# Finer attention stages (one per score matmul and per mix quarter) and a reordered global stage plan for a four-block fused layer kernel

A Trainium2 kernel in raw Bass, reviewed for correctness before it was run.

## The reference

~~~python
import numpy as np
import jax
import jax.numpy as jnp
def _softmax(x, axis=-1):
    return jax.nn.softmax(x, axis=axis)
def _gelu(x):
    return jax.nn.gelu(x, approximate=True)
def _silu(x):
    return jax.nn.silu(x)
def _sigmoid(x):
    return jax.nn.sigmoid(x)
def _layernorm(x, axis=-1, eps=1e-05):
    m = jnp.mean(x, axis=axis, keepdims=True)
    v = jnp.var(x, axis=axis, keepdims=True)
    return (x - m) / jnp.sqrt(v + eps)
def _scatter_add(tgt, idx, src, axis=0):
    return tgt.at[idx].add(src)
def _segment_sum(src, seg, n):
    return jax.ops.segment_sum(src, seg, n)
kernel_name = 'mk_hybrid_d1_jaxref_r8_4f498b'
def setup_inputs(seed: int=0):
    np.random.seed(seed)
    _w = jnp.asarray
    def _L0_attn_a_setup():
        import jax, jax.numpy as jnp
        import numpy as np
        B, T, C = (4, 256, 128)
        QH = 4
        D = C // QH
        EPS = 1e-05
        def _layernorm(x, g, b):
            mu = jnp.mean(x, axis=-1, keepdims=True)
            var = jnp.mean(jnp.square(x - mu), axis=-1, keepdims=True)
            return (x - mu) * jax.lax.rsqrt(var + EPS) * g + b
        key = jax.random.key(seed)
        k1, k2, k3 = jax.random.split(key, 3)
        residual = jax.random.normal(k1, (B, T, C), dtype=jnp.float32)
        w_fc = jax.random.normal(k2, (C, C), dtype=jnp.float32) * (1.0 / np.sqrt(C))
        w_proj = jax.random.normal(k3, (C, C), dtype=jnp.float32) * (1.0 / np.sqrt(C))
        ln_g = jnp.ones((C,), dtype=jnp.float32)
        ln_b = jnp.zeros((C,), dtype=jnp.float32)
        return {'residual': residual, 'w_fc': w_fc, 'w_proj': w_proj, 'ln_g': ln_g, 'ln_b': ln_b}
    _L0_attn_a_in = _L0_attn_a_setup()
    def _L0_attn_b_setup():
        import jax, jax.numpy as jnp
        import numpy as np
        B, S, H_HID, H = (4, 512, 128, 16)
        D = H_HID // H
        def _gated_deltanet(x, Wq, bq, Wk, bk, Wv, bv, Wbeta, bbeta, Wo, bo):
            batch, seq, _ = x.shape
            q = (x @ Wq + bq).reshape(batch, seq, H, D)
            k = (x @ Wk + bk).reshape(batch, seq, H, D)
            v = (x @ Wv + bv).reshape(batch, seq, H, D)
            k = k / (jnp.linalg.norm(k, axis=-1, keepdims=True) + 1e-06)
            beta = jax.nn.sigmoid(x @ Wbeta + bbeta)[..., None]
            q = jnp.transpose(q, (1, 0, 2, 3))
            k = jnp.transpose(k, (1, 0, 2, 3))
            v = jnp.transpose(v, (1, 0, 2, 3))
            beta = jnp.transpose(beta, (1, 0, 2, 3))
            def _step(Sm, inputs):
                q_t, k_t, v_t, beta_t = inputs
                Sk = jnp.einsum('bhde,bhe->bhd', Sm, k_t)
                delta = v_t - Sk
                Sm = Sm + beta_t[..., None] * jnp.einsum('bhd,bhe->bhde', delta, k_t)
                o_t = jnp.einsum('bhde,bhe->bhd', Sm, q_t)
                return (Sm, o_t)
            S0 = jnp.zeros((batch, H, D, D), dtype=x.dtype)
            _, outputs = jax.lax.scan(_step, S0, (q, k, v, beta))
            outputs = jnp.transpose(outputs, (1, 0, 2, 3)).reshape(batch, seq, H_HID)
            return outputs @ Wo + bo
        key = jax.random.key(seed)
        ks = jax.random.split(key, 12)
        sc = 1.0 / np.sqrt(H_HID)
        return {'x': jax.random.normal(ks[0], (B, S, H_HID), jnp.float32), 'Wq': jax.random.normal(ks[1], (H_HID, H_HID), jnp.float32) * sc, 'bq': jnp.zeros((H_HID,), jnp.float32), 'Wk': jax.random.normal(ks[2], (H_HID, H_HID), jnp.float32) * sc, 'bk': jnp.zeros((H_HID,), jnp.float32), 'Wv': jax.random.normal(ks[3], (H_HID, H_HID), jnp.float32) * sc, 'bv': jnp.zeros((H_HID,), jnp.float32), 'Wbeta': jax.random.normal(ks[4], (H_HID, H), jnp.float32) * sc, 'bbeta': jnp.zeros((H,), jnp.float32), 'Wo': jax.random.normal(ks[5], (H_HID, H_HID), jnp.float32) * sc, 'bo': jnp.zeros((H_HID,), jnp.float32)}
    _L0_attn_b_in = _L0_attn_b_setup()
    def _L0_ffn_setup():
        import jax, jax.numpy as jnp
        import numpy as np
        HIDDEN = 128
        NUM_EXPERTS = 8
        TOP_K = 2
        B, S = (2, 256)
        key = jax.random.key(seed)
        k1, k2, k3, k4, k5 = jax.random.split(key, 5)
        d, dff, E = (HIDDEN, 4 * HIDDEN, NUM_EXPERTS)
        x = jax.random.normal(k1, (B, S, d), dtype=jnp.float32)
        W1 = jax.random.normal(k2, (E, d, dff), dtype=jnp.float32) * (1.0 / np.sqrt(d))
        b1 = jax.random.normal(k3, (E, dff), dtype=jnp.float32) * 0.01
        W2 = jax.random.normal(k4, (E, dff, d), dtype=jnp.float32) * (1.0 / np.sqrt(dff))
        b2 = jax.random.normal(k5, (E, d), dtype=jnp.float32) * 0.01
        return {'x': x, 'W1': W1, 'b1': b1, 'W2': W2, 'b2': b2}
    _L0_ffn_in = _L0_ffn_setup()
    _d = {'L0_attn_a_residual': _L0_attn_a_in['residual'], 'L0_attn_a_w_fc': _L0_attn_a_in['w_fc'], 'L0_attn_a_w_proj': _L0_attn_a_in['w_proj'], 'L0_attn_a_ln_g': _L0_attn_a_in['ln_g'], 'L0_attn_a_ln_b': _L0_attn_a_in['ln_b'], 'L0_attn_b_Wq': _L0_attn_b_in['Wq'], 'L0_attn_b_bq': _L0_attn_b_in['bq'], 'L0_attn_b_Wk': _L0_attn_b_in['Wk'], 'L0_attn_b_bk': _L0_attn_b_in['bk'], 'L0_attn_b_Wv': _L0_attn_b_in['Wv'], 'L0_attn_b_bv': _L0_attn_b_in['bv'], 'L0_attn_b_Wbeta': _L0_attn_b_in['Wbeta'], 'L0_attn_b_bbeta': _L0_attn_b_in['bbeta'], 'L0_attn_b_Wo': _L0_attn_b_in['Wo'], 'L0_attn_b_bo': _L0_attn_b_in['bo'], 'L0_ffn_W1': _L0_ffn_in['W1'], 'L0_ffn_b1': _L0_ffn_in['b1'], 'L0_ffn_W2': _L0_ffn_in['W2'], 'L0_ffn_b2': _L0_ffn_in['b2']}
    _x0 = _d['L0_attn_a_residual']
    _d['L0_attn_a_residual'] = jax.random.normal(jax.random.fold_in(jax.random.key(seed), 1), (2, 1024, 128), dtype=_x0.dtype)
    del _x0
    return _d
def reference(L0_attn_a_residual, L0_attn_a_w_fc, L0_attn_a_w_proj, L0_attn_a_ln_g, L0_attn_a_ln_b, L0_attn_b_Wq, L0_attn_b_bq, L0_attn_b_Wk, L0_attn_b_bk, L0_attn_b_Wv, L0_attn_b_bv, L0_attn_b_Wbeta, L0_attn_b_bbeta, L0_attn_b_Wo, L0_attn_b_bo, L0_ffn_W1, L0_ffn_b1, L0_ffn_W2, L0_ffn_b2):
    def _L0_attn_a_ref(residual, w_fc, w_proj, ln_g, ln_b):
        import jax, jax.numpy as jnp
        import numpy as np
        B, T, C = (4, 256, 128)
        QH = 4
        D = C // QH
        EPS = 1e-05
        def _layernorm(x, g, b):
            mu = jnp.mean(x, axis=-1, keepdims=True)
            var = jnp.mean(jnp.square(x - mu), axis=-1, keepdims=True)
            return (x - mu) * jax.lax.rsqrt(var + EPS) * g + b
        Bx, Tx, Cx = residual.shape
        x = _layernorm(residual, ln_g, ln_b)
        q = x.reshape(Bx, Tx, QH, D).transpose(0, 2, 1, 3)
        k = w_fc.reshape(-1, D)
        v = w_proj.T.reshape(-1, D)
        scores = jnp.einsum('bhtd,sd->bhts', q, k)
        p = jnp.square(jax.nn.relu(scores))
        out = jnp.einsum('bhts,sd->bhtd', p, v)
        out = out.transpose(0, 2, 1, 3).reshape(Bx, Tx, Cx)
        return residual + out
    def _L0_attn_b_ref(x, Wq, bq, Wk, bk, Wv, bv, Wbeta, bbeta, Wo, bo):
        import jax, jax.numpy as jnp
        import numpy as np
        B, S, H_HID, H = (4, 512, 128, 16)
        D = H_HID // H
        def _gated_deltanet(x, Wq, bq, Wk, bk, Wv, bv, Wbeta, bbeta, Wo, bo):
            batch, seq, _ = x.shape
            q = (x @ Wq + bq).reshape(batch, seq, H, D)
            k = (x @ Wk + bk).reshape(batch, seq, H, D)
            v = (x @ Wv + bv).reshape(batch, seq, H, D)
            k = k / (jnp.linalg.norm(k, axis=-1, keepdims=True) + 1e-06)
            beta = jax.nn.sigmoid(x @ Wbeta + bbeta)[..., None]
            q = jnp.transpose(q, (1, 0, 2, 3))
            k = jnp.transpose(k, (1, 0, 2, 3))
            v = jnp.transpose(v, (1, 0, 2, 3))
            beta = jnp.transpose(beta, (1, 0, 2, 3))
            def _step(Sm, inputs):
                q_t, k_t, v_t, beta_t = inputs
                Sk = jnp.einsum('bhde,bhe->bhd', Sm, k_t)
                delta = v_t - Sk
                Sm = Sm + beta_t[..., None] * jnp.einsum('bhd,bhe->bhde', delta, k_t)
                o_t = jnp.einsum('bhde,bhe->bhd', Sm, q_t)
                return (Sm, o_t)
            S0 = jnp.zeros((batch, H, D, D), dtype=x.dtype)
            _, outputs = jax.lax.scan(_step, S0, (q, k, v, beta))
            outputs = jnp.transpose(outputs, (1, 0, 2, 3)).reshape(batch, seq, H_HID)
            return outputs @ Wo + bo
        return _gated_deltanet(x, Wq, bq, Wk, bk, Wv, bv, Wbeta, bbeta, Wo, bo)
    def _L0_ffn_ref(x, W1, b1, W2, b2):
        import jax, jax.numpy as jnp
        import numpy as np
        HIDDEN = 128
        NUM_EXPERTS = 8
        TOP_K = 2
        B, S = (2, 256)
        Bm, Sm, d = x.shape
        E = W1.shape[0]
        x_flat = x.reshape(-1, d)
        h = jnp.mod(x_flat[:, :TOP_K].sum(axis=1).astype(jnp.int32), E)
        sel = jnp.stack([h, jnp.mod(h + 1, E)], axis=1)
        def step(acc, params):
            e, W1e, b1e, W2e, b2e = params
            w = jnp.any(sel == e, axis=1).astype(x.dtype) / TOP_K
            y = jnp.maximum(x_flat @ W1e + b1e, 0.0) @ W2e + b2e
            return (acc + w[:, None] * y, None)
        init = jnp.zeros_like(x_flat)
        out_flat, _ = jax.lax.scan(step, init, (jnp.arange(E), W1, b1, W2, b2))
        return out_flat.reshape(Bm, Sm, d)
    x = L0_attn_a_residual
    x = x + _L0_attn_a_ref(_layernorm(x, axis=-1), L0_attn_a_w_fc, L0_attn_a_w_proj, L0_attn_a_ln_g, L0_attn_a_ln_b)
    x = x + _L0_ffn_ref(_layernorm(x, axis=-1), L0_ffn_W1, L0_ffn_b1, L0_ffn_W2, L0_ffn_b2)
    x = x + _L0_attn_b_ref(_layernorm(x, axis=-1), L0_attn_b_Wq, L0_attn_b_bq, L0_attn_b_Wk, L0_attn_b_bk, L0_attn_b_Wv, L0_attn_b_bv, L0_attn_b_Wbeta, L0_attn_b_bbeta, L0_attn_b_Wo, L0_attn_b_bo)
    x = x + _L0_ffn_ref(_layernorm(x, axis=-1), L0_ffn_W1, L0_ffn_b1, L0_ffn_W2, L0_ffn_b2)
    return x
_drawn_inputs = setup_inputs
def setup_inputs(seed=0):
    import zlib
    import numpy as np
    out = dict(_drawn_inputs(seed))
    spreads = {'L0_attn_a_ln_g': (1.0, 0.2),
     'L0_attn_a_ln_b': (0.0, 0.1),
     'L0_attn_b_bq': (0.0, 0.1),
     'L0_attn_b_bk': (0.0, 0.1),
     'L0_attn_b_bv': (0.0, 0.1),
     'L0_attn_b_bbeta': (0.0, 0.1),
     'L0_attn_b_bo': (0.0, 0.1)}
    factors = {'L0_ffn_b1': 8.0, 'L0_ffn_b2': 5.635}
    for name, (base, spread) in spreads.items():
        noise = np.random.default_rng([zlib.crc32(name.encode()), seed]).standard_normal(out[name].shape)
        drawn = base * np.exp(spread * noise) if base else spread * noise
        out[name] = jnp.asarray(drawn.astype(out[name].dtype))
    for name, factor in factors.items():
        out[name] = (out[name] * factor).astype(out[name].dtype)
    return out
~~~

## The kernel before

This version passed the check below.

Parts that the change does not touch are left out, as marked.

~~~python
from contextlib import ExitStack
import concourse.bass as bass
from concourse import mybir
ALU = mybir.AluOpType
ACT = mybir.ActivationFunctionType
F32 = mybir.dt.float32
AX_X = mybir.AxisListType.X
P = 128
C = 128
NB = 2
BLK = 8
QT_ = 4
NT = 2
NQ = NT * BLK // QT_
GB = P // NB
NE = 8
FF = 512
FC = FF // P
AH = 4
AD = C // AH
NM = 4
H = 16
D = C // H
R = 2 * D
PW = 3 * C + H
SEG = 16
EPS = 1e-5
ROUND = 2.0 ** 23
ROUND_S = 1.5 * 2.0 ** 23
Y_STAGES = ("bias2", "bias2ed", "project", "out", "outed")
def spread(own, other):
    s, other, n_other, filling = [], list(other), len(other), False
    for n, stage in enumerate(own):
        s.append(stage)
        filling = stage[0] in ("down", "mix") or filling and stage[0] not in ("weigh", "mixed")
        while n_other - len(other) < n_other * (n + 1) // len(own):
            if filling and other[0][0] in Y_STAGES:
                break
            s.append(other.pop(0))
            if s[-1][0] in ("bias2", "out"):
                s.append(other.pop(0))
    return s + other
def attend(q):
    s = []
    for h in range(AH):
        s.append(("score", q, h))
        if h:
            s.append(("mix", q, h - 1))
    return s + [("mix", q, AH - 1), ("mixed", q)]
def norm(what, q):
    return [("stats", what, q), ("norm", what, q)]
def turn_x(what, q):
    return [("turn", "x", what, q)]
def route(f):
    return [("route", f), ("turn", "w", f), ("bias2", f), ("bias2ed", f)]
def experts(units, more):
    s, before = [], []
    for unit in units:
        own = [("up", *unit, c) for c in range(FC)] + before
        before = [("down", *unit, i) for i in range(QT_)] + [("weigh", *unit)]
        s += spread(own, more.get(unit, []))
    return s + before
def passes(*fs):
    return [(f, e) for f in fs for e in range(NE)]
def project(q):
    return [("project", q, i) for i in range(QT_)] + [("lengths", q)]
def blocks(t, half):
    s = [("block", t, j, part) for j in range(half * QT_, (half + 1) * QT_) for part in range(4)]
    return s + [("block", t, BLK, 3)] * half
def transfers(t):
    return ([("turn", "P", t, n) for n in range(2)] + [("turn", "Q", t, n) for n in range(2)]
            + [("unfold", t, n) for n in range(2)] + [("add", t)])
def chain(t):
    return [("state", t, g) for g in range(GB if t == 0 else GB - 1)]
def turn_states(t):
    return [("turn", "S", t, n) for n in range(2)] + [("carry", 0)] * (t == 0)
def read(t, half):
    return [("read", t, j) for j in range(half * QT_, (half + 1) * QT_)]
def put_out(t, half):
    return [("turn", "O", t, half), ("out", t, half), ("outed", t, half)]
def mingle(*lists):
    at = [((n + 0.5) / len(l), k, n) for k, l in enumerate(lists) for n in range(len(l))]
    return [lists[k][n] for _, k, n in sorted(at)]
def plan():
    def taken(stages, n):
        out = stages[:n]
        del stages[:n]
        return out
    s = norm("Y", 0) + norm("Z", 0) + turn_x("Z", 0) + attend(0) + norm("F", 0) + turn_x("F", 0)
    s += experts(passes(0), {(0, 0): route(0), (0, 3): norm("Y", 1), (0, 4): norm("Z", 1), (0, 5): turn_x("Z", 1)})
    m = blocks(0, 0)
    a = attend(1)
    s += norm("D", 0) + taken(a, 1) + turn_x("D", 0) + project(0) + taken(a, 3) + [("keys", 0)]
    s += spread(a, taken(m, 5)) + norm("F", 1) + turn_x("F", 1)
    more = {(1, u): taken(m, 2) for u in range(NE)}
    more[1, 0] += route(1)
    more[1, 6] += norm("Y", 2)
    more[1, 7] += norm("Z", 2) + turn_x("Z", 2)
    s += experts(passes(1), more)
    m += blocks(0, 1)
    a = attend(2)
    s += norm("D", 1) + taken(a, 1) + turn_x("D", 1) + project(1) + taken(a, 3) + [("keys", 1)]
    s += spread(a, taken(m, 5)) + norm("F", 2) + turn_x("F", 2)
    more = {(2, u): taken(m, 2) for u in range(NE)}
    more[2, 0] += route(2)
    more[2, 5] += norm("Y", 3)
    more[2, 6] += norm("Z", 3) + turn_x("Z", 3) + transfers(0)
    c = chain(0)
    more[2, 7] += taken(c, 8)
    s += experts(passes(2), more)
    m += blocks(1, 0)
    a = attend(3)
    s += norm("D", 2) + taken(a, 1) + turn_x("D", 2) + project(2) + mingle(taken(a, 3), taken(c, 6)) + [("keys", 2)]
    s += spread(a, mingle(taken(m, 6), taken(c, 10))) + norm("F", 3) + turn_x("F", 3)
    more = {(3, u): mingle(taken(m, 3), taken(c, 8)) for u in range(5)}
    more[3, 0] += route(3)
    more[3, 5] = turn_states(0) + read(0, 0)[:2]
    more[3, 6] = read(0, 0)[2:] + put_out(0, 0)
    more[3, 7] = norm("F", 4) + turn_x("F", 4) + read(0, 1)[:2]
    more[4, 0] = route(4) + read(0, 1)[2:]
    more[4, 1] = norm("D", 3) + turn_x("D", 3) + project(3)
    m += blocks(1, 1)
    more[4, 2] = put_out(0, 1)
    more[4, 3] = [("keys", 3)] + taken(m, 2)
    for u in range(4, NE):
        more[4, u] = taken(m, 2)
    more[4, 7] = norm("F", 5) + turn_x("F", 5) + more[4, 7]
    for u in range(3):
        more[5, u] = taken(m, 2)
    more[5, 0] += route(5)
    more[5, 3] = taken(m, 99) + transfers(1)
    c = chain(1)
    for u in range(4, NE):
        more[5, u] = taken(c, 10)
    s += experts(passes(3, 4, 5), more)
    s += c + turn_states(1) + read(1, 0) + put_out(1, 0) + norm("F", 6) + turn_x("F", 6)
    more = {(6, 0): route(6) + read(1, 1), (6, 1): put_out(1, 1), (6, 5): norm("F", 7), (6, 6): turn_x("F", 7), (6, 7): route(7)}
    s += experts(passes(6, 7), more)
    return s
def layer_kernel(nc, residual, w_fc, w_proj, ln_g, ln_b, Wq, bq, Wk, bk, Wv, bv, Wbeta, bbeta, Wo, bo,
                 W1, b1, W2, b2, out):
    stages = plan()
    def order(*kinds):
        return {s: n for n, s in enumerate(x for x in stages if x[0] in kinds)}
    norm_no = order("norm")
    turn_no = order("turn")
    turns = 2 + len(turn_no)
    score_no = order("score")
    up_no = order("up")
    y_no = {}
    for s in stages:
        if s[0] == "mix" and s[2] == 0:
            y_no["mix", s[1]] = len(y_no)
        elif s[0] in ("bias2", "project", "out"):
            y_no[s] = len(y_no)
        elif s[0] == "down" and s[3] == 0:
            y_no["down", s[1], s[2]] = len(y_no)
    z_no, z = {}, 0
    for s in stages:
        if s[0] == "score":
            z_no[s] = z
            z += NM
        elif s[0] == "up":
            z_no[s] = z
            z += 1
    state_no, unfold_no, read_no = order("state"), order("unfold"), order("read")
    out_no = order("out")
    with ExitStack() as ctx:
        def sb(name, shape):
            return ctx.enter_context(nc.sbuf_tensor(name, [P, *shape], F32))
        def bank(name):
            return ctx.enter_context(nc.psum_tensor(name, [P, 512], F32))
        def sem(name):
            return ctx.enter_context(nc.semaphore(name))
        X = sb("X", [NB * BLK, C])
        w1 = sb("w1", [NE, FF])
        w2 = sb("w2", [NE, FC, C])
        b1_cols = sb("b1_cols", [NE * FC])
        b2_rows = sb("b2_rows", [C])
        table_k = sb("table_k", [NM, AH, P])
        table_v = sb("table_v", [NM, AD])
        gain = sb("gain", [1])
        shift = sb("shift", [1])
        w_in = sb("w_in", [PW])
        b_in = sb("b_in", [PW])
        w_out = sb("w_out", [C])
        b_out = sb("b_out", [C])
        ones = sb("ones", [P])
        ident = sb("ident", [P])
        numbers = sb("numbers", [NE])
        halves = sb("halves", [2 * P])
        stat = sb("stat", [2, QT_, 6])
        mv = sb("mv", [2, QT_, 2])
        var_eps = sb("var_eps", [2, QT_])
        rstd = sb("rstd", [2, QT_])
        YN = sb("YN", [4, QT_, C])
        zT = sb("zT", [2, QT_ * P])
        dT = sb("dT", [2, QT_ * P])
        xT = sb("xT", [2, QT_ * P])
        rt = sb("rt", [8, QT_])
        hit = sb("hit", [QT_, NE])
        wt = sb("wt", [4, QT_, NE])
        wT = sb("wT", [2, QT_ * P])
        hid = sb("hid", [2, 4, 512])
        qkvb = sb("qkvb", [BLK, PW])
        nkb = sb("nkb", [BLK, C])
        beta = sb("beta", [QT_, H])
        kn = sb("kn", [3, QT_, H])
        M = sb("M", [R, H, D])
        tmp = sb("tmp", [R, H, D])
        by_q = sb("by_q", [R, H, D])
        dl = sb("dl", [R, H])
        res = sb("res", [NB, BLK, R, H])
        pT = sb("pT", [D, P])
        qT = sb("qT", [D, P])
        first = sb("first", [NB, D])
        unfolded = sb("unfolded", [2, H, D, NB, SEG])
        ST = sb("ST", [D, P])
        S = sb("S", [D, H, D])
        O = sb("O", [BLK, H, D])
        early = M[:, :, :, :].rearrange("p r h e -> p (r h e)")
        wfc, wproj, b1_rows = (early[:, i * C:(i + 1) * C] for i in range(3))
        wfc4 = early[:, 3 * C:(3 + NM) * C].rearrange("p (m h d) -> p m h d", m=NM, h=AH)
        oT = pT
        TB = [bank(f"TB{i}") for i in range(2)]
        ZB = [bank(f"ZB{i}") for i in range(2)]
        YB = [bank(f"YB{i}") for i in range(2)]
        CB = ctx.enter_context(nc.psum_tensor("CB", [P, NB, GB, D], F32))
# ... lines 229 to 239 left out
        turn_full = sem("turn_full")
        turn_used = sem("turn_used")
        z_full = sem("z_full")
        z_used = sem("z_used")
        squared = sem("squared")
        y_full = sem("y_full")
        y_used = sem("y_used")
# ... lines 247 to 261 left out
        N_SMALL = 7
        def quad(t, q):
            return t[:, q * QT_:(q + 1) * QT_, :]
        def flat(ap):
            return ap.rearrange("p a b -> p (a b)")
        def x_dram(a, q, b):
            t, half = divmod(q, 2)
            return a[b].rearrange("(t g j) c -> t g j c", t=NT, j=BLK)[t, :, half * QT_:(half + 1) * QT_, :]
        def x_rows(q, b):
            return X[b * GB:(b + 1) * GB, q * QT_:(q + 1) * QT_, :]
        def turned(s):
            return 2 + turn_no[s] + 1
        block = ctx.enter_context(nc.Block())
        @block.sync
        def _(sp):
# ... lines 277 to 299 left out
            def unfold(t, seg):
                n = t * (GB // SEG) + seg
                if n >= 2:
                    was, part = divmod(n - 2, GB // SEG)
                    last = min((part + 1) * SEG, GB if was == 0 else GB - 1) - 1
                    sp.wait_ge(state_full, state_no["state", was, last] + 1)
                sp.wait_ge(turn_used, turned(("turn", "P", t, 1)))
                for h in range(H):
                    sp.dma_start(unfolded[h * D:(h + 1) * D, n % 2, h, :, :, :],
                                 pT[h:P:H, :, :].rearrange("x e (b g) -> x e b g", b=NB)
                                 [:, :, :, seg * SEG:(seg + 1) * SEG]).then_inc(unfold_in[n % 2], 16)
            sp.wait_ge(unfold_zeroed, 1)
            for s in stages:
                if s[0] == "unfold":
                    unfold(s[1], s[2])
                elif s[0] == "state" and s[2] in (SEG, 2 * SEG):
                    unfold(s[1], s[2] // SEG + 1)
            for q in range(NQ):
# ... lines 318 to 322 left out
        def _(pool):
# ... lines 324 to 329 left out
            pool.wait_ge(pool_consts, 2)
            pool.memset(table_k[:, :, :, :], 0.0)
            pool.memset(ones[:, :], 1.0)
            pool.iota(numbers[:, :], pattern=[[1, NE]], base=0, channel_multiplier=0,
                      allow_small_or_imprecise_dtypes=True)
            pool.memset(ST[:, :, 0:P:GB], 0.0).then_inc(pool_consts, 1)
            unfold_set = False
            for s in stages:
                if s[0] == "stats":
                    n = norm_no["norm", s[1], s[2]]
                    pool.wait_ge(var_ready, n + 1)
                    pool.tensor_scalar(var_eps[:, n % 2, :], mv[:, n % 2, :, 1], EPS, 1.0, ALU.add,
# ... lines 342 to 345 left out
                elif s[0] == "lengths":
                    pool.wait_ge(length2_ready, s[1] + 1)
                    pool.tensor_tensor(flat(kn[:, 1, :, :]), flat(kn[:, 0, :, :]), halves[:, P:P + QT_ * H],
                                       ALU.pow).then_inc(length_ready, 1)
                elif s[0] == "block" and s[3] == 3 and s[2] < BLK:
                    b, j = s[1:3]
                    n = b * BLK + j
# ... lines 353 to 355 left out
                    pool.tensor_tensor(by_q[:, :, :, :].rearrange("p r h e -> p r (h e)"),
                                       M[:, :, :, :].rearrange("p r h e -> p r (h e)"),
                                       qkvb[:, j, 0:C].rearrange("p (o c) -> p o c", o=1).to_broadcast([P, R, C]),
                                       ALU.mult).then_inc(by_q_ready, 1)
                if not unfold_set and s[0] == "up":
                    unfold_set = True
                    pool.memset(unfolded[:, :, :, :, :, :], 0.0).then_inc(unfold_zeroed, 1)
        @block.tensor
        def _(pe):
            fills = [0]
            def turn(parts, n):
                bank_ = TB[n % 2]
                if n >= 2:
                    pe.wait_ge(turn_used, n - 1)
                for at, ap, rows, cols in parts:
                    last = pe.transpose(bank_[0:rows, at:at + cols], ap, ident[0:cols, 0:cols])
                last.then_inc(turn_full, 1)
            def y_bank(key):
                n = y_no[key]
                if n >= 2:
                    pe.wait_ge(y_used, n - 1)
                return YB[n % 2]
            pe.wait_ge(ident_ready, 1)
            pe.wait_ge(consts_in, 16 * N_SMALL)
            pe.wait_ge(wfc4_ready, 1)
            turn([(m * P, flat(wfc4[:, m, :, :]), P, P) for m in range(NM)], 0)
            turn([(0, wproj, P, P), (P, b1_rows[0:NE * FC, :], P, NE * FC)], 1)
            pe.wait_ge(pool_consts, 3)
            unfolds = 0
            for s in stages:
                kind = s[0]
                if kind == "turn":
                    n = 2 + turn_no[s]
                    what = s[1]
                    if what == "x":
                        k = norm_no["norm", s[2], s[3]]
                        pe.wait_ge(norm_ready, k + 1)
                        turn([(i * P, YN[:, k % 4, i, :], P, P) for i in range(QT_)], n)
                    elif what == "w":
                        pe.wait_ge(route_ready, s[2] + 1)
                        turn([(i * P, wt[:, s[2] % 4, i, :], NE, P) for i in range(QT_)], n)
                    elif what == "P":
                        pe.wait_ge(m_ready, BLK * (s[2] + 1))
                        turn([(i * P, flat(M[:, D:R, :, 4 * s[3] + i]), P, P) for i in range(4)], n)
                    elif what == "Q":
                        pe.wait_ge(m_ready, BLK * (s[2] + 1))
                        turn([(i * P, flat(M[:, 4 * s[3] + i, :, :]), P, P) for i in range(4)], n)
                    elif what == "S":
                        pe.wait_ge(state_ready, GB if s[2] == 0 else 2 * GB)
                        turn([(i * P, ST[:, 4 * s[3] + i, :], P, P) for i in range(4)], n)
                    elif what == "O":
                        pe.wait_ge(o_ready, read_no["read", s[2], 4 * s[3] + 3] + 1)
                        turn([(i * P, O[:, 4 * s[3] + i, :, :].rearrange("p h d -> p (h d)"), P, P)
                              for i in range(4)], n)
                elif kind == "score":
                    q, h = s[1:]
                    pe.wait_ge(turn_used, turned(("turn", "x", "Z", q)))
                    for m in range(NM):
                        z = z_no[s] + m
                        if z >= 2:
                            pe.wait_ge(z_used, z - 1)
                        pe.matmul(ZB[z % 2][:, :], table_k[:, m, h, :], zT[:, q % 2, :], start=True,
                                  stop=True).then_inc(z_full, 1)
                elif kind == "mix":
                    q, h = s[1:]
                    k = score_no["score", q, h]
                    if h == 0:
                        y_bank(("mix", q))
                    yb = YB[y_no["mix", q] % 2]
                    pe.wait_ge(squared, NM * (k + 1))
                    for i in range(QT_):
                        for m in range(NM):
                            last = pe.matmul(yb[:, i * C + h * AD:i * C + (h + 1) * AD],
                                             hid[:, k % 2, m, i * P:(i + 1) * P], table_v[:, m, :],
                                             start=(m == 0), stop=(m == NM - 1))
                    if h == AH - 1:
                        last.then_inc(y_full, 1)
                elif kind == "bias2":
                    f = s[1]
                    pe.wait_ge(turn_used, turned(("turn", "w", f)))
                    yb = y_bank(s)
                    for i in range(QT_):
                        last = pe.matmul(yb[:, i * C:(i + 1) * C], wT[0:NE, f % 2, i * P:(i + 1) * P],
                                         b2_rows[0:NE, :], start=True, stop=True)
                    last.then_inc(y_full, 1)
                elif kind == "up":
                    f, e, c = s[1:]
                    if e == 0 and c == 0:
                        pe.wait_ge(ff_in, 16 * 2 * NE)
                        pe.wait_ge(turn_used, turned(("turn", "x", "F", f)))
                    z = z_no[s]
                    if z >= 2:
                        pe.wait_ge(z_used, z - 1)
                    pe.matmul(ZB[z % 2][:, :], w1[:, e, c * P:(c + 1) * P], xT[:, f % 2, :], start=True,
                              stop=True).then_inc(z_full, 1)
                elif kind == "down":
                    f, e, i = s[1:]
                    u = f * NE + e
                    if i == 0:
                        y_bank(("down", f, e))
                        pe.wait_ge(z_used, z_no["up", f, e, FC - 1] + 1)
                    yb = YB[y_no["down", f, e] % 2]
                    for c in range(FC):
                        last = pe.matmul(yb[:, i * C:(i + 1) * C], hid[:, u % 2, c, i * P:(i + 1) * P],
                                         w2[:, e, c, :], start=(c == 0), stop=(c == FC - 1))
                    if i == QT_ - 1:
                        last.then_inc(y_full, 1)
                elif kind == "project":
                    q, i = s[1:]
                    if i == 0:
                        pe.wait_ge(w_in_in, 16 * 9)
                        pe.wait_ge(turn_used, turned(("turn", "x", "D", q)))
                    pe.matmul(y_bank(s)[:, 0:PW], dT[:, q % 2, i * P:(i + 1) * P], w_in[:, :], start=True,
                              stop=True).then_inc(y_full, 1)
                elif kind == "add":
                    t = s[1]
                    pe.wait_ge(turn_used, turned(("turn", "Q", t, 1)))
                    if t:
                        pe.wait_ge(state_ready, GB)
                    for b in range(NB):
                        pe.matmul(CB[:, b, :, :], ident[:, :],
                                  qT[:, :, b * GB:(b + 1) * GB].rearrange("p d g -> p g d"),
                                  start=True, stop=True)
                elif kind == "state":
                    t, g = s[1:]
                    n = t * (GB // SEG) + g // SEG
                    if g % SEG == 0:
                        pe.wait_ge(unfold_in[n % 2], 16 * H * (n // 2 + 1))
                    if t or g:
                        pe.wait_ge(state_ready, t * (GB + 1) + g)
                    for b in range(NB):
                        last = pe.matmul(CB[:, b, g, :],
                                         unfolded[:, n % 2, :, :, b, g % SEG].rearrange("p h e -> p (h e)"),
                                         ST[:, :, b * GB + g], start=False, stop=True, skip_group_check=True)
                    last.then_inc(state_full, 1)
                elif kind == "out":
                    b, n = s[1:]
                    pe.wait_ge(turn_used, turned(("turn", "O", b, n)))
                    yb = y_bank(s)
                    for i in range(QT_):
                        pe.matmul(yb[:, i * C:(i + 1) * C], ones[0:1, :], b_out[0:1, :], start=True, stop=False)
                        last = pe.matmul(yb[:, i * C:(i + 1) * C], oT[:, n * QT_ + i, :], w_out[:, :],
                                         start=False, stop=True)
                    last.then_inc(y_full, 1)
        @block.scalar
        def _(act):
            act.wait_ge(pool_consts, 3)
            act.wait_ge(turn_full, 1)
            for h in range(AH):
                rows = slice(h * AD, (h + 1) * AD)
                last = act.activation(table_k[rows, :, h, :], TB[0][rows, :].rearrange("p (m c) -> p m c", m=NM),
                                      ACT.Copy)
            last.then_inc(turn_used, 1)
            act.wait_ge(turn_full, 2)
            act.activation(table_v[:, :, :], TB[1][:, 0:C].rearrange("p (m d) -> p m d", m=NM), ACT.Copy)
            act.activation(b1_cols[:, :], TB[1][:, P:P + NE * FC], ACT.Copy).then_inc(turn_used, 1)
            for s in stages:
                kind = s[0]
                if kind == "turn":
                    n = 2 + turn_no[s]
                    act.wait_ge(turn_full, n + 1)
                    tb = TB[n % 2]
                    four = tb[:, :].rearrange("p (i t) -> p i t", i=4)
                    what = s[1]
                    if what == "x" and s[2] == "Z":
                        act.wait_ge(consts_in, 16 * N_SMALL)
                        ins = act.activation(zT[:, s[3] % 2, :], tb[:, :], ACT.Identity, bias=shift[:, 0:1],
                                             scale=gain[:, 0:1])
                    elif what == "x" and s[2] == "F":
                        ins = act.activation(xT[:, s[3] % 2, :], tb[:, :], ACT.Copy)
                    elif what == "x":
                        ins = act.activation(dT[:, s[3] % 2, :], tb[:, :], ACT.Copy)
                    elif what == "w":
                        ins = act.activation(wT[0:NE, s[2] % 2, :], tb[0:NE, :], ACT.Copy)
                    elif what == "P":
                        ins = act.activation(pT[:, 4 * s[3]:4 * s[3] + 4, :], four, ACT.Copy)
                    elif what == "Q":
                        ins = act.activation(qT[:, 4 * s[3]:4 * s[3] + 4, :], four, ACT.Copy)
                    elif what == "S":
                        ins = act.activation(S[:, 4 * s[3]:4 * s[3] + 4, :, :],
                                             tb[:, :].rearrange("p (d h e) -> p d h e", d=4, h=H), ACT.Copy)
                    elif what == "O":
                        ins = act.activation(oT[:, 4 * s[3]:4 * s[3] + 4, :], four, ACT.Copy)
                    ins.then_inc(turn_used, 1)
                elif kind == "score":
                    k = score_no[s]
                    for m in range(NM + 1):
                        if m < NM:
                            z = z_no[s] + m
                            act.wait_ge(z_full, z + 1)
                            act.activation(hid[:, k % 2, m, :], ZB[z % 2][:, :], ACT.Relu).then_inc(z_used, 1)
                        if m:
                            act.wait_ge(z_used, z_no[s] + m)
                            act.activation(hid[:, k % 2, m - 1, :], hid[:, k % 2, m - 1, :], ACT.Square)\
                               .then_inc(squared, 1)
                elif kind == "up":
                    f, e, c = s[1:]
                    u = f * NE + e
                    z = z_no[s]
                    act.wait_ge(z_full, z + 1)
                    n = e * FC + c
                    act.activation(hid[:, u % 2, c, :], ZB[z % 2][:, :], ACT.Relu,
                                   bias=b1_cols[:, n:n + 1]).then_inc(z_used, 1)
                elif kind == "lengths":
                    q = s[1]
                    act.wait_ge(y_used, y_no["project", q, QT_ - 1] + 1)
                    if q:
                        act.wait_ge(keys_ready, q)
                    act.activation(beta[:, :, :], qkvb[:, (q % 2) * QT_:(q % 2 + 1) * QT_, 3 * C:PW], ACT.Sigmoid).then_inc(beta_ready, 1)
                elif kind == "state":
                    t, g = s[1:]
                    act.wait_ge(state_full, state_no[s] + 1)
                    to = ST[:, :, g + 1:P:GB].rearrange("p d b -> p b d") if g < GB - 1 else first[:, :, :]
                    act.activation(to, CB[:, :, g, :], ACT.Copy).then_inc(state_ready, 1)
                elif kind == "carry":
                    act.wait_ge(turn_full, 2 + turn_no["turn", "S", 0, 1] + 1)
                    act.wait_ge(state_ready, GB)
                    act.activation(ST[:, :, 0:P:GB].rearrange("p d b -> p b d"), first[:, :, :], ACT.Copy)\
                       .then_inc(state_ready, 1)
        @block.vector
        def _(dve):
            links = [0]
            def link(ins):
                links[0] += 1
                ins.then_inc(dve_done, 1)
                dve.wait_ge(dve_done, links[0])
            dve.wait_ge(consts_in, 16 * N_SMALL)
            for m in range(NM):
                last = dve.tensor_copy(wfc4[:, m, :, :], wfc[:, m * AD:(m + 1) * AD]
                                       .rearrange("p (o d) -> p o d", o=1).to_broadcast([P, AH, AD]))
            last.then_inc(wfc4_ready, 1)
            dve.wait_ge(pool_consts, 3)
            for s in stages:
                kind = s[0]
                if kind == "stats":
                    what, q = s[1:]
                    n = norm_no["norm", what, q]
                    if what == "Y":
                        dve.wait_ge(x_in[q], 16 * NB)
                    src = YN[:, norm_no["norm", "Y", q] % 4, :, :] if what == "Z" else quad(X, q % NQ)
                    for i in range(QT_):
                        last = dve.bn_stats(stat[:, n % 2, i, :], src[:, i, :])
                    link(last)
                    for i in range(QT_):
                        last = dve.bn_aggr(mv[:, n % 2, i, :], stat[:, n % 2, i, :])
                    last.then_inc(var_ready, 1)
                elif kind == "norm":
                    what, q = s[1:]
                    n = norm_no[s]
                    src = YN[:, norm_no["norm", "Y", q] % 4, :, :] if what == "Z" else quad(X, q % NQ)
                    dve.wait_ge(rstd_ready, n + 1)
                    old = [t for t in turn_no if t[1] == "x" and norm_no["norm", t[2], t[3]] == n - 4]
                    if old:
                        dve.wait_ge(turn_full, 2 + turn_no[old[0]] + 1)
                    for i in range(QT_):
                        last = dve.tensor_scalar(YN[:, n % 4, i, :], src[:, i, :], mv[:, n % 2, i, 0:1],
                                                 rstd[:, n % 2, i:i + 1], ALU.subtract, ALU.mult)
                    last.then_inc(norm_ready, 1)
                    dve.wait_ge(norm_ready, n + 1)
                    if what == "Y":
                        link(dve.tensor_tensor(flat(quad(X, q)), flat(quad(X, q)), flat(YN[:, n % 4, :, :]),
                                               ALU.add))
                elif kind in ("mixed", "bias2ed", "outed"):
                    if kind == "mixed":
                        y, q = y_no["mix", s[1]], s[1]
                    elif kind == "bias2ed":
                        y, q = y_no["bias2", s[1]], s[1] % NQ
# ... lines 623 to 627 left out
                    dve.wait_ge(y_used, y + 1)
                elif kind == "route":
                    f = s[1]
                    y = YN[:, norm_no["norm", "F", f] % 4, :, :]
                    sm, ab, rd, up_, fl, ng, t8, hh = (rt[:, i, :] for i in range(8))
                    link(dve.tensor_tensor(sm, y[:, :, 0], y[:, :, 1], ALU.add))
# ... lines 634 to 653 left out
                    if f >= 4:
                        dve.wait_ge(turn_full, 2 + turn_no["turn", "w", f - 4] + 1)
                    dve.tensor_tensor(w[:, :, 1:NE], hit[:, :, 1:NE], hit[:, :, 0:NE - 1], ALU.add)
                    dve.tensor_tensor(w[:, :, 0:1], hit[:, :, 0:1], hit[:, :, NE - 1:NE], ALU.add)\
                       .then_inc(route_ready, 1)
                    dve.wait_ge(route_ready, f + 1)
                elif kind == "weigh":
# ... lines 661 to 663 left out
                    for i in range(QT_):
                        xq = X[:, (f % NQ) * QT_ + i, :]
                        last = dve.scalar_tensor_tensor(out=xq, in0=YB[y % 2][:, i * C:(i + 1) * C],
                                                        scalar=wt[:, f % 4, i, e:e + 1], in1=xq, op0=ALU.mult,
                                                        op1=ALU.add)
                    last.then_inc(y_used, 1)
                    dve.wait_ge(y_used, y + 1)
                elif kind == "project":
                    q, i = s[1:]
                    y = y_no[s]
# ... lines 674 to 677 left out
                elif kind == "lengths":
# ... lines 679 to 685 left out
                    dve.wait_ge(length2_ready, q + 1)
                elif kind == "keys":
                    q = s[1]
                    js = slice((q % 2) * QT_, (q % 2 + 1) * QT_)
# ... lines 690 to 693 left out
                    def over_row(a):
                        return a.rearrange("p j (h o) -> p j h o", o=1).to_broadcast([P, QT_, H, D])
                    link(dve.tensor_tensor(k4, k4, over_row(kn[:, 2, :, :]), ALU.mult))
                    dve.wait_ge(beta_ready, q + 1)
# ... lines 698 to 701 left out
                elif kind == "block":
# ... lines 703 to 720 left out
                    elif part == 2:
                        if j == 0 and b:
                            dve.wait_ge(turn_full, 2 + turn_no["turn", "Q", b - 1, 1] + 1)
                        to = M if j == 0 else tmp
                        nkb_j = nkb[:, j, :].rearrange("p (o h e) -> p o h e", o=1, h=H).to_broadcast([P, R, H, D])
# ... lines 726 to 728 left out
                    else:
# ... lines 730 to 736 left out
                        if j == 0:
                            rows = M[:, D:R, :, :].rearrange("p r h e -> p (r h e)")
                            for e in range(D):
                                diag = rows[:, e * C + e:(e + 1) * C:D]
                                last = dve.tensor_scalar(diag, diag, 1.0, None, ALU.add)
                        elif j < BLK:
                            last = dve.tensor_tensor(m3, m3, t3, ALU.add)
                        if j < BLK:
                            last.then_inc(m_ready, 1)
                            dve.wait_ge(m_ready, n + 1)
                elif kind == "read":
                    b, j = s[1:]
                    if j == 0:
                        dve.wait_ge(turn_used, turned(("turn", "S", b, 1)))
                        if b:
                            dve.wait_ge(turn_full, 2 + turn_no["turn", "O", b - 1, 1] + 1)
                    t4 = tmp[:, 0:D, :, :]
                    back = res[:, b, j, D:R, :].rearrange("p e (o h) -> p o h e", o=1).to_broadcast([P, D, H, D])
# ... lines 755 to 759 left out
_INS = ["L0_attn_a_residual", "L0_attn_a_w_fc", "L0_attn_a_w_proj", "L0_attn_a_ln_g", "L0_attn_a_ln_b",
# ... lines 761 to 763 left out
def kernel(**inputs):
# ... lines 765 to 770 left out
    for name in _INS:
        a = _np.ascontiguousarray(inputs[name])
        arrays[f"in_{name}"] = a
        args.append(nc.dram_tensor(f"in_{name}", a.shape, _mybir.dt.from_np(a.dtype), kind="ExternalInput").ap())
    shape = inputs["L0_attn_a_residual"].shape
    args.append(nc.dram_tensor("out_0", shape, _mybir.dt.float32, kind="ExternalOutput").ap())
    layer_kernel(nc, *args)
    r = _run(nc, [arrays], core_ids=[0])
    return r.results[0]["out_0"]
~~~

## The change

The attention stages are split: a `score` stage now covers one of the four memory tiles, and a `mix` stage covers one of the four row groups, so that other work can slot in between them at a finer grain. The plan is rebalanced around this. State-chain steps and recurrence blocks are mingled with single score and mix stages, some norms and the routing of pass 5 move earlier, and the transfers of the first half move to the last unit of pass 2. Numbering of the Z banks becomes one `order("score", "up")`, and the Relu and Square sequence on ScalarE keeps its one-step lag.

~~~diff
--- before.py
+++ after.py
@@ -42,12 +42,12 @@
     return s + other
 def attend(q):
     s = []
     for h in range(AH):
-        s.append(("score", q, h))
+        s += [("score", q, h, m) for m in range(NM)]
         if h:
-            s.append(("mix", q, h - 1))
-    return s + [("mix", q, AH - 1), ("mixed", q)]
+            s += [("mix", q, h - 1, i) for i in range(QT_)]
+    return s + [("mix", q, AH - 1, i) for i in range(QT_)] + [("mixed", q)]
 def norm(what, q):
     return [("stats", what, q), ("norm", what, q)]
 def turn_x(what, q):
     return [("turn", "x", what, q)]
@@ -89,53 +89,56 @@
     s = norm("Y", 0) + norm("Z", 0) + turn_x("Z", 0) + attend(0) + norm("F", 0) + turn_x("F", 0)
     s += experts(passes(0), {(0, 0): route(0), (0, 3): norm("Y", 1), (0, 4): norm("Z", 1), (0, 5): turn_x("Z", 1)})
     m = blocks(0, 0)
     a = attend(1)
-    s += norm("D", 0) + taken(a, 1) + turn_x("D", 0) + project(0) + taken(a, 3) + [("keys", 0)]
-    s += spread(a, taken(m, 5)) + norm("F", 1) + turn_x("F", 1)
+    s += norm("D", 0) + taken(a, 4) + turn_x("D", 0) + project(0) + taken(a, 16) + [("keys", 0)]
+    s += spread(a, taken(m, 4)) + norm("F", 1) + turn_x("F", 1)
     more = {(1, u): taken(m, 2) for u in range(NE)}
     more[1, 0] += route(1)
-    more[1, 6] += norm("Y", 2)
-    more[1, 7] += norm("Z", 2) + turn_x("Z", 2)
+    more[1, 5] = mingle(more[1, 5], norm("Y", 2))
+    more[1, 6] = mingle(more[1, 6], norm("Z", 2))
+    more[1, 7] += turn_x("Z", 2)
     s += experts(passes(1), more)
     m += blocks(0, 1)
     a = attend(2)
-    s += norm("D", 1) + taken(a, 1) + turn_x("D", 1) + project(1) + taken(a, 3) + [("keys", 1)]
-    s += spread(a, taken(m, 5)) + norm("F", 2) + turn_x("F", 2)
+    s += norm("D", 1) + taken(a, 4) + turn_x("D", 1) + project(1) + taken(a, 16) + [("keys", 1)]
+    s += spread(a, taken(m, 4)) + norm("F", 2) + turn_x("F", 2)
     more = {(2, u): taken(m, 2) for u in range(NE)}
     more[2, 0] += route(2)
-    more[2, 5] += norm("Y", 3)
-    more[2, 6] += norm("Z", 3) + turn_x("Z", 3) + transfers(0)
+    more[2, 5] = mingle(more[2, 5], norm("Y", 3))
+    more[2, 6] = mingle(more[2, 6], norm("Z", 3))
+    more[2, 7] += transfers(0) + turn_x("Z", 3)
+    s += experts(passes(2), more)
     c = chain(0)
-    more[2, 7] += taken(c, 8)
-    s += experts(passes(2), more)
     m += blocks(1, 0)
     a = attend(3)
-    s += norm("D", 2) + taken(a, 1) + turn_x("D", 2) + project(2) + mingle(taken(a, 3), taken(c, 6)) + [("keys", 2)]
-    s += spread(a, mingle(taken(m, 6), taken(c, 10))) + norm("F", 3) + turn_x("F", 3)
+    s += norm("D", 2) + taken(a, 4) + turn_x("D", 2) + project(2) + mingle(taken(a, 16), taken(c, 14)) + [("keys", 2)]
+    s += mingle(a, taken(m, 4), taken(c, 12)) + norm("F", 3) + turn_x("F", 3)
     more = {(3, u): mingle(taken(m, 3), taken(c, 8)) for u in range(5)}
     more[3, 0] += route(3)
     more[3, 5] = turn_states(0) + read(0, 0)[:2]
     more[3, 6] = read(0, 0)[2:] + put_out(0, 0)
-    more[3, 7] = norm("F", 4) + turn_x("F", 4) + read(0, 1)[:2]
+    more[3, 7] = norm("F", 4) + read(0, 1)[:1] + turn_x("F", 4) + read(0, 1)[1:2]
     more[4, 0] = route(4) + read(0, 1)[2:]
     more[4, 1] = norm("D", 3) + turn_x("D", 3) + project(3)
     m += blocks(1, 1)
-    more[4, 2] = put_out(0, 1)
+    more[4, 2] = put_out(0, 1) + norm("F", 5)
     more[4, 3] = [("keys", 3)] + taken(m, 2)
     for u in range(4, NE):
         more[4, u] = taken(m, 2)
-    more[4, 7] = norm("F", 5) + turn_x("F", 5) + more[4, 7]
-    for u in range(3):
+    more[4, 6] = turn_x("F", 5) + more[4, 6]
+    for u in range(4):
         more[5, u] = taken(m, 2)
-    more[5, 0] += route(5)
-    more[5, 3] = taken(m, 99) + transfers(1)
+    more[4, 7] += [("route", 5)]
+    more[5, 0] = route(5)[1:] + more[5, 0]
+    more[5, 3] += transfers(1)
     c = chain(1)
     for u in range(4, NE):
-        more[5, u] = taken(c, 10)
+        more[5, u] = taken(c, 9)
     s += experts(passes(3, 4, 5), more)
     s += c + turn_states(1) + read(1, 0) + put_out(1, 0) + norm("F", 6) + turn_x("F", 6)
-    more = {(6, 0): route(6) + read(1, 1), (6, 1): put_out(1, 1), (6, 5): norm("F", 7), (6, 6): turn_x("F", 7), (6, 7): route(7)}
+    more = {(6, 0): route(6) + read(1, 1), (6, 1): put_out(1, 1), (6, 5): norm("F", 7), (6, 6): turn_x("F", 7),
+            (6, 7): route(7)}
     s += experts(passes(6, 7), more)
     return s
 def layer_kernel(nc, residual, w_fc, w_proj, ln_g, ln_b, Wq, bq, Wk, bk, Wv, bv, Wbeta, bbeta, Wo, bo,
                  W1, b1, W2, b2, out):
@@ -144,26 +147,17 @@
         return {s: n for n, s in enumerate(x for x in stages if x[0] in kinds)}
     norm_no = order("norm")
     turn_no = order("turn")
     turns = 2 + len(turn_no)
-    score_no = order("score")
-    up_no = order("up")
     y_no = {}
     for s in stages:
-        if s[0] == "mix" and s[2] == 0:
+        if s[0] == "mix" and s[2] == s[3] == 0:
             y_no["mix", s[1]] = len(y_no)
         elif s[0] in ("bias2", "project", "out"):
             y_no[s] = len(y_no)
         elif s[0] == "down" and s[3] == 0:
             y_no["down", s[1], s[2]] = len(y_no)
-    z_no, z = {}, 0
-    for s in stages:
-        if s[0] == "score":
-            z_no[s] = z
-            z += NM
-        elif s[0] == "up":
-            z_no[s] = z
-            z += 1
+    z_no = order("score", "up")
     state_no, unfold_no, read_no = order("state"), order("unfold"), order("read")
     out_no = order("out")
     with ExitStack() as ctx:
         def sb(name, shape):
@@ -407,29 +401,29 @@
                         pe.wait_ge(o_ready, read_no["read", s[2], 4 * s[3] + 3] + 1)
                         turn([(i * P, O[:, 4 * s[3] + i, :, :].rearrange("p h d -> p (h d)"), P, P)
                               for i in range(4)], n)
                 elif kind == "score":
-                    q, h = s[1:]
-                    pe.wait_ge(turn_used, turned(("turn", "x", "Z", q)))
-                    for m in range(NM):
-                        z = z_no[s] + m
-                        if z >= 2:
-                            pe.wait_ge(z_used, z - 1)
-                        pe.matmul(ZB[z % 2][:, :], table_k[:, m, h, :], zT[:, q % 2, :], start=True,
-                                  stop=True).then_inc(z_full, 1)
+                    q, h, m = s[1:]
+                    if h == m == 0:
+                        pe.wait_ge(turn_used, turned(("turn", "x", "Z", q)))
+                    z = z_no[s]
+                    if z >= 2:
+                        pe.wait_ge(z_used, z - 1)
+                    pe.matmul(ZB[z % 2][:, :], table_k[:, m, h, :], zT[:, q % 2, :], start=True,
+                              stop=True).then_inc(z_full, 1)
                 elif kind == "mix":
-                    q, h = s[1:]
-                    k = score_no["score", q, h]
-                    if h == 0:
+                    q, h, i = s[1:]
+                    k = q * AH + h
+                    if h == i == 0:
                         y_bank(("mix", q))
                     yb = YB[y_no["mix", q] % 2]
-                    pe.wait_ge(squared, NM * (k + 1))
-                    for i in range(QT_):
-                        for m in range(NM):
-                            last = pe.matmul(yb[:, i * C + h * AD:i * C + (h + 1) * AD],
-                                             hid[:, k % 2, m, i * P:(i + 1) * P], table_v[:, m, :],
-                                             start=(m == 0), stop=(m == NM - 1))
-                    if h == AH - 1:
+                    if i == 0:
+                        pe.wait_ge(squared, NM * (k + 1))
+                    for m in range(NM):
+                        last = pe.matmul(yb[:, i * C + h * AD:i * C + (h + 1) * AD],
+                                         hid[:, k % 2, m, i * P:(i + 1) * P], table_v[:, m, :],
+                                         start=(m == 0), stop=(m == NM - 1))
+                    if h == AH - 1 and i == QT_ - 1:
                         last.then_inc(y_full, 1)
                 elif kind == "bias2":
                     f = s[1]
                     pe.wait_ge(turn_used, turned(("turn", "w", f)))
@@ -537,18 +531,16 @@
                     elif what == "O":
                         ins = act.activation(oT[:, 4 * s[3]:4 * s[3] + 4, :], four, ACT.Copy)
                     ins.then_inc(turn_used, 1)
                 elif kind == "score":
-                    k = score_no[s]
-                    for m in range(NM + 1):
-                        if m < NM:
-                            z = z_no[s] + m
-                            act.wait_ge(z_full, z + 1)
-                            act.activation(hid[:, k % 2, m, :], ZB[z % 2][:, :], ACT.Relu).then_inc(z_used, 1)
-                        if m:
-                            act.wait_ge(z_used, z_no[s] + m)
-                            act.activation(hid[:, k % 2, m - 1, :], hid[:, k % 2, m - 1, :], ACT.Square)\
-                               .then_inc(squared, 1)
+                    q, h, m = s[1:]
+                    k = q * AH + h
+                    z = z_no[s]
+                    act.wait_ge(z_full, z + 1)
+                    act.activation(hid[:, k % 2, m, :], ZB[z % 2][:, :], ACT.Relu).then_inc(z_used, 1)
+                    for n in range(max(m - 1, 0), m + (m == NM - 1)):
+                        act.wait_ge(z_used, z + 1 + n - m)
+                        act.activation(hid[:, k % 2, n, :], hid[:, k % 2, n, :], ACT.Square).then_inc(squared, 1)
                 elif kind == "up":
                     f, e, c = s[1:]
                     u = f * NE + e
                     z = z_no[s]
~~~

## The check

The check is the build for the chip, then a run in the instruction-level simulator with its race detector on. The run must end, and the outputs must be finite and agree with the reference within bounds. The ways it can end:

A. it passes
B. a data race: two accesses to the same memory (SBUF, PSUM or DRAM) that nothing orders, a PSUM bank conflict among them
C. a semaphore race: a wait that different increments can meet, or an increment or clear that is not ordered with a wait and can change what the wait sees
D. deadlock or hang: instructions wait on each other for ever, whether the build finds the cycle, the simulator stops, or the run times out
E. NaN or inf turns up in an output or on the way
F. wrong values: finite, but they differ from the reference by more than the check allows
G. a read of memory that was never written or still holds another tile's data, or an access out of bounds
H. the build refuses the kernel: no space, an operand or instruction that the hardware rules do not allow, or a check of the builder such as low-precision accumulation
I. the chip stops the program with an error

## The review, before the run

All engines walk the same list, so a wait is safe when its producer stands earlier in the list or in the same stage. The review looks for a moved stage that breaks this, then for scratch buffers whose lifetime now overlaps another stage.

**Z banks and `hid`.** The Square wait is `act.wait_ge(z_used, z + 1 + n - m)`. It is right only if the four scores of one head have consecutive `z_no`. Attend stages are mixed only with `block`, `state`, `keys`, `project`, `lengths` and turns, never with `up`, so they are consecutive. The `n` ranges for m=0..3 are none, {0}, {1}, {2,3}. That is four `squared` increments per head in the old order, matching `NM * (k + 1)` with `k = q * AH + h`. `hid[k % 2]` is rewritten for head h+2 only after a score matmul that follows `mix` h on PE. The list order inside `attend` guarantees this, and `mingle` and `spread` preserve it.

**Y banks.** `y_bank(("mix", q))` runs at `h == i == 0`, and `y_full` rises once, at the last head and last `i`. No other Y stage may stand between. `taken(a, 4)` is head 0's scores only, so all of `project` precedes the first mix. The next 16 are score 1, mix 0, score 2, mix 1. The remaining 13 meet only `keys`, blocks and states. Each accumulation group (m=0..3) stays inside one stage.

**`spread` around `bias2` and `out`.** Unit (5,0) carries turn w, bias2, bias2ed and two blocks over nine own stages. bias2 and bias2ed land after the fourth `up`, before the downs fill a bank. In unit (4,2), out and outed land at the same point; stats F5 follows the last down and norm F5 follows the weigh. That weigh writes quad 0, while F5 reads quad 1 after its `outed`.

**Block counts.**
- `blocks(0,0)`: 4+12=16, finished in (1,5).
- `blocks(0,1)`: 4+13=17, finished in (2,6), before `transfers(0)` in (2,7).
- `blocks(1,0)`: 4+12=16, finished in (3,3), before the first `read`. `tmp` is therefore not shared in flight.
- `blocks(1,1)`: 2+8+7=17, the last in (5,3) ahead of `transfers(1)`.

**State counts.** chain(0) is 14+12+32+6=64, finished in (3,4), before `turn_states(0)` in (3,5). chain(1) is 36 plus the 27 left in `c`. `oT` aliases `pT`, and its first write is in (3,6), after every unfold of the first half has been consumed.

**Norm buffers.** The numbering is unchanged: Y2=7, Z2=8, Y3=11, Z3=12, F4=15, D3=16, F5=17. Each `YN[n % 4]` rewrite waits on the turn of n-4, which is always earlier. For F5 that is D2. `mv` and `rstd` at `[n % 2]` are free, because norm n-2 has finished on VectorE. In (1,5) the order is block part 2, stats, part 3, norm. The norm code touches no `tmp`, and Pool produces `rstd` at the stats stage, before it waits for part 3.

**Early route 5.** It reads `YN[1]`, which is not written again, and writes `wt[1]`, last used by pass 1. The F5 turn writes `xT[1]` after every `up` of pass 3; pass 4 uses `xT[0]`.

**CB.** State matmuls accumulate with `start=False` on bits set by `add`. The Trainium skill's PSUM page says a starting matmul clears bits for its own bank only. The extra interleaving writes ZB, YB and TB, so CB keeps its bits.

**Removed waits.** The Z-turn wait now runs only at `h == m == 0`, and the `squared` wait only at `i == 0`. PE program order covers the rest.

**Names.** `score_no` and `up_no` are gone. No visible line still uses them.

**Numerics.** The operations and the order of the sums into each X quad are unchanged.

Least trusted place: VectorE scratch inside the elided block and `lengths` code, given the new positions of parts. The counts above show no `lengths`, `keys` or `read` between parts 2 and 3 of one block.

A 91%, B 3%, C 1%, D 2%, E 0.5%, F 1.5%, G 0.5%, H 0.5%, I 0%.

Forecast: A

## The result

The version passed the check.

## Which parts matter

Each of these was run through the same check:

- the change without its part at lines 46 to 49 (from `s.append(("score", q, h))`) of the kernel before: was refused by the build ("IndexError: tuple index out of range /   line 769, in kernel: layer_kernel(nc, *args) /   line 153, in layer_kernel: if s[0] == "mix" and s[2] == s[3] == 0:")
- the change without its part at lines 93 to 114 (from `s += norm("D", 0) + taken(a, 1) + turn_x("D", 0) + project(0) + taken(`) of the kernel before: passed the check

## Why

The first risk is the split `score` stage. ScalarE still runs Relu, then Square one step behind it, through `for n in range(max(m - 1, 0), m + (m == NM - 1))`. For m = 0 to 3 this gives no Square, Square 0, Square 1, and Squares 2 and 3. A head therefore still raises `squared` four times, which is what `pe.wait_ge(squared, NM * (k + 1))` counts, with `k = q * AH + h`. If the upper end stopped at `m`, the fourth increment would be missing. PE at `mix` would then wait for a count that ScalarE does not reach in that head (not run).

The wait before each Square, `act.wait_ge(z_used, z + 1 + n - m)`, names the count reached when Relu n of that head has finished. Without it, Square would read what the same engine had just written with no semaphore ordering the two (not run).

The second risk is the Y bank that stays open across many `mix` stages. `y_bank(("mix", q))` runs at `h == i == 0`, and `y_full` rises only at the last head and row group. The plan keeps every other Y stage out of that span. `taken(a, 4)` takes head 0's four scores, so all of `project` precedes the first mix. `mixed` is the last entry of `attend`.

Had the first take been 12, the four `mix` stages of head 0 would precede `project`. Call the mix bank number y. The second `project` would be y + 2 and would wait on PE for `y_used` to reach y + 1. The last `mix`, which lets VectorE release bank y, stands later in the same PE program, so PE would wait for itself (not run).

The third risk is accumulation. `mix` is split by row group, not by memory tile, so each group of `start=(m == 0), stop=(m == NM - 1)` stays inside one stage. The Trainium skill's PSUM page says that a starting matmul clears the written-bits of its whole bank and quadrants, though not the data. Two unfinished groups in one Y bank would therefore lose partial sums. `CB` keeps its bits, because the stages interleaved with the chain write only ZB, YB and TB.

The fourth risk is the moved stages:
- `transfers(0)` follows the last of the 4 + 13 parts of `blocks(0, 1)`.
- `transfers(1)` follows the last of the 2 + 8 + 7 parts of `blocks(1, 1)`.
- The 64 states of the first chain (14 + 12 + 32 + 6) end before `turn_states(0)`.
- The second chain is 36 + 27 = 63.
- Norm F5 comes after `outed` of its own quad. It is norm 17, so it rewrites the slot of norm 13 after that norm's turn.
- The earlier `route` 5 writes `wt[1]`, whose last user is pass 1.

The runs settle two points. Without the new `attend`, the build stops at `s[2] == s[3] == 0`, because an old mix stage has no fourth entry. That shows the two edits belong together, and it says nothing about synchronisation.

With the old plan lines 93 to 114, the version still passes. There `taken(a, 1)` puts `project` between the scores of one head, so neither whole-head takes nor the new places of those stages are needed to pass.

The runs do not test the later plan lines, the Square wait or the removed repeated waits one by one. Some block, lengths and keys code is left out above, so its scratch buffers cannot be traced in full.

## On a chip

No run on a chip is shown, so the pass leaves real timing and the result on hardware open. The sums in `CB` and the Y banks rest on the written-bit rules that the Trainium skill's PSUM page reports as measured on trn2. That page also warns that broken accumulation there raises no error, so the first chip run should be compared with the reference.

## The review in hindsight

The forecast was right. What decided it was counting instead of trusting the plan: 33 attend stages split as 4, 16 and 13, the block parts of each half, 64 and 63 states, and the slot of every moved norm. The `spread` arithmetic for units (4,2) and (5,0) closed the danger of a Y stage landing inside an open bank there.

Two steps claimed too much. The review said of the Square wait that "It is right only if the four scores of one head have consecutive `z_no`." Consecutive numbers are enough but not required. If other Z stages stood between, the Z number of score n would be at most `z - m + n`, so the wait would only be stricter. It would still be met by ScalarE's own earlier Relus. The review also said that each `YN[n % 4]` rewrite waits on the turn of norm n-4. A Y norm has no turn, so norms 4, 7, 11 and 15 take no such wait; the readers of those slots all run on VectorE, which waits for them ahead of the rewrite. Neither point affected the forecast.

The review looked at the new places in `plan()` only. The run with lines 93 to 114 restored shows that the stage split passes the check under the old order of that part too.

## What to carry to other kernels

When a stage is cut into smaller ones, check that each accumulation group stays whole inside one piece, or that no starting matmul in its bank can come between its pieces, that increments per group still equal the waited count, and that every reader of the stage tuple changed with it. A mismatched tuple failed loudly here, at build. For a buffer held open across the pieces, list every stage the scheduler can now put between them and check that none claims the same buffer or counts on the semaphores that guard it. For moved work, count the stages taken from each list to see that producers stand before their consumers, and check that a wait still orders each pair.
